# Slot attention, two expert layers and a gated running-average mixer

A Trainium2 kernel in raw Bass, and a series of changes to it. Each change is traced through the code, then its result is given.

Eight head pairs run as `body` calls: pair 0, a loop of four pairs that also run the 64 routed experts, a loop of two combine pairs that gather expert rows into `yg` and add them into `acc`, and a last pair. SP loads weights, ACT copies out their high parts, Pool subtracts these to get the low parts, takes powers and issues the gathers, PE multiplies and transposes, ACT and DVE empty PSUM and do the elementwise work. The two banks `G` alternate between uses, with `s_gfull`, `s_gD` and `s_gA` handing them over. A tail then computes the `wqkv` product, running sums over tokens, and dense expert passes through `w_hi` and `w_lo`, tracked by the counters of a `Dense` object. Only semaphore waits order one engine against another, and `link` makes DVE wait for its own instruction.

## The inputs

The reference program's inputs, by name, type and shape:

~~~text
L0_attn_hidden_states: float32 [1, 1024, 256]
L0_attn_Wq: float32 [256, 1024]
L0_attn_Wk: float32 [256, 1024]
L0_attn_Wv: float32 [256, 2048]
L0_attn_Wg: float32 [256, 2048]
L0_attn_Ws: float32 [256, 1024]
L0_attn_Wo: float32 [2048, 256]
L0_attn_g_norm_weight: float32 [128]
L0_ffn_gate_w: float32 [64, 256]
L0_ffn_w13: float32 [64, 256, 256]
L0_ffn_w2: float32 [64, 256, 128]
L1_attn_w_qkv: float32 [768, 256]
L1_attn_w_swiglu: float32 [2048, 256]
L1_attn_w_out: float32 [256, 1024]
L1_ffn_gate_w: float32 [256, 32]
L1_ffn_wg: float32 [32, 256, 96]
L1_ffn_wu: float32 [32, 256, 96]
L1_ffn_wd: float32 [32, 96, 256]
L1_ffn_sg: float32 [256, 192]
L1_ffn_su: float32 [256, 192]
L1_ffn_sd: float32 [192, 256]
~~~

## The kernel

This version passes the check below. Parts that the changes do not touch are left out, as marked.

~~~python
from contextlib import ExitStack
import concourse.bass as bass
from concourse import mybir
F32, F32R, I32 = mybir.dt.float32, mybir.dt.float32r, mybir.dt.int32
ALU = mybir.AluOpType
ACT = mybir.ActivationFunctionType
AX = mybir.AxisListType.X
P = 128
T, D = 1024, 256
TT = T // P
KD = D // P
NP = 8
HALF = T // 2
EPS_LN, EPS_O, EPS_RMS = 1e-5, 1e-5, 1.1920929e-07
E0, TOP0, F0 = 64, 8, 128
E1, TOP1, F1, SH = 32, 6, 96, 2
ESW = 8
WROW = 4 * P + D
CAP, HC = 192, 96
JUNK = E0 * CAP
LISTED = JUNK + T * TOP0
STEPS = 16
EXPERT_PAIRS = E0 // STEPS
EP = E0 + 4
IDX = 2 * (E0 + 6)
RING = 4
USES = [("tr", 8, "A"), ("v", 4, "A"), ("s", 2, "D"), ("k", 2, "A"), ("q", 2, "D"), ("pvT", 2, "D"),
        ("oT", 4, "D"), ("wo", 4, "D"), ("g", 4, "D")]
LAST_USES = [("tr", 8, "A"), ("v", 4, "A"), ("pvT", 2, "D"), ("oT", 4, "D"), ("wo", 4, "D"), ("g", 4, "D"),
# ... lines 30 to 36 left out
FIRST_USE, TAKEN_BY = laid_out(USES)
LAST_FIRST, LAST_TAKEN_BY = laid_out(LAST_USES)
NG, NGD, NGA = len(TAKEN_BY), TAKEN_BY.count("D"), TAKEN_BY.count("A")
PRO, PRO_D, PRO_A = 6, 4, 2
PASSES = ((1, 0), (0, 1), (0, 0))
# ... lines 42 to 46 left out
    def at(self, per, k):
        v = self.off * per + k
        return v if isinstance(self.j, int) else self.j * per + v
    def use(self, name, i=0):
        return (LAST_FIRST if self.last else FIRST_USE)[name] + i
    def full(self, n):
        return self.at(NG, PRO + n + 1)
# ... lines 54 to 67 left out
def build(nc, x, wqks, wvg, wo, gnw, gate0, w0, wqkv, wsw, gate1, w1, out):
    listed = nc.dram_tensor("listed", (LISTED, 1), I32, kind="Internal").ap()
    xn_rows = nc.dram_tensor("xn_rows", (T, D), F32, kind="Internal").ap()
    y_rows = nc.dram_tensor("y_rows", (JUNK + 1, D), F32, kind="Internal").ap()
    ctx = ExitStack()
    with ctx:
        def sb(name, *shape, dt=F32, stack=ctx):
            return stack.enter_context(nc.sbuf_tensor(name, [P, *shape], dt))
        def sem(name):
            return ctx.enter_context(nc.semaphore(name))
        bank = [ctx.enter_context(nc.psum_tensor(f"bank{i}", [P, 512], F32)) for i in range(8)]
        G = bank[0:2]
        SC, OUT, ST = bank[2], bank[3], bank[4]
        XT, GU, YB = bank[5], bank[6], bank[7]
# ... lines 82 to 172 left out
        thq, thT, wcT = v_sb, gT, oT
        h_f32 = kT[:].rearrange("p (a t) -> p a t", a=2)
        wk, wv = o_sb, o_n
        kvT = qbd[:].rearrange("p (k c) h t -> p k (c h t)", k=KD)
        wcum = pbd[:].rearrange("p (k c) h t -> p k (c h t)", k=KD)
        kvcum = ker[:].rearrange("p c a t -> p (c a t)")[:, 0:KD * T].rearrange("p (k t) -> p k t", k=KD)
        yT = kvcum
        names = """s_x s_c s_pool s_dve s_var s_rstd s_xn s_xT s_xTe s_lg s_sh s_ex s_comb s_gw s_wqks s_wvg s_wo s_wos
            s_gfull s_gD s_gA s_e s_eb s_rT s_sc s_mask s_out s_okD s_oA s_st s_stc s_sub s_pv s_th s_sq s_ms s_pw s_on
            s_att s_chosen s_rank s_slot s_xnd s_zero s_scat s_listed s_listf s_lT s_idx s_flag s_flagi
            s_T s_Te s_gus s_sl s_hs s_ys s_ye s_cadd s_w8
            s_qkv s_qkve s_qsq s_qms s_qpw s_thw s_wvv s_t3 s_t3e s_yT s_rqk s_done s_gates s_tick s_wh s_wl s_xh s_xl s_half s_yc""".split()
        (s_x, s_c, s_pool, s_dve, s_var, s_rstd, s_xn, s_xT, s_xTe, s_lg, s_sh, s_ex, s_comb, s_gw, s_wqks, s_wvg, s_wo,
         s_wos, s_gfull, s_gD, s_gA, s_e, s_eb, s_rT, s_sc, s_mask, s_out, s_okD, s_oA, s_st, s_stc, s_sub, s_pv, s_th,
         s_sq, s_ms, s_pw, s_on, s_att, s_chosen, s_rank, s_slot, s_xnd, s_zero, s_scat, s_listed, s_listf, s_lT, s_idx,
         s_flag, s_flagi, s_T, s_Te, s_gus, s_sl, s_hs, s_ys, s_ye, s_cadd, s_w8,
         s_qkv, s_qkve, s_qsq, s_qms, s_qpw, s_thw, s_wvv, s_t3, s_t3e, s_yT, s_rqk, s_done, s_gates, s_tick, s_wh, s_wl, s_xh, s_xl, s_half, s_yc) = map(sem, names)
        s_we = [sem(f"s_we{i}") for i in range(RING)]
        s_xg = [sem(f"s_xg{i}") for i in range(RING)]
        s_yst = [sem(f"s_yst{i}") for i in range(2)]
        s_yg = [sem(f"s_yg{i}") for i in range(2)]
        fall, dense = Dense(sem, "fall"), Dense(sem, "dense")
        block = ctx.enter_context(nc.Block())
        def score_bank(pair, m):
            return SC if pair.experts or m % 2 == 0 else XT
        def pair_bodies(eng, body):
            with eng.Fori(0, EXPERT_PAIRS) as j:
                body(Pair(j, 1, experts=True))
            with eng.Fori(0, 2) as j:
                body(Pair(j, 1 + EXPERT_PAIRS, combine=True))
            body(Pair(0, NP - 1))
        @block.sync
        def _(sp):
            sp.dma_start(acc[:], x.rearrange("(c p) d -> p c d", p=P)).then_inc(s_x, 16)
            sp.dma_start(wqks_sb[:], wqks[0]).then_inc(s_wqks, 16)
            sp.dma_start(gate0_sb[:], gate0).then_inc(dense.w[0], 16)
            sp.dma_start(gnw_sb[:], gnw).then_inc(s_gw, 16)
            sp.dma_start(gate1_sb[:], gate1).then_inc(dense.w[1], 16)
            sp.wait_ge(s_c, 9)
            sp.dma_start(listed[0:JUNK, :].rearrange("(a b) o -> a (b o)", a=P), zero_i[:]).then_inc(s_zero, 16)
            sp.dma_start(y_rows[JUNK:JUNK + 1, :], pbd[0:1, 0, :, :].rearrange("p a b -> p (a b)")).then_inc(s_zero, 16)
            sp.wait_ge(s_xn, TT)
            sp.dma_start(xn_rows.rearrange("(c p) d -> p c d", p=P), xn[:]).then_inc(s_xnd, 16)
            for e in range(RING):
                sp.dma_start(wex[:, e, :], w0[e]).then_inc(s_we[e], 16)
            def body(pair):
                if not pair.last:
                    sp.wait_ge(s_wl, pair.at(2, 1))
                    sp.wait_ge(s_wqks, pair.at(16, 16))
                    sp.dma_start(wqks_sb[:], wqks[pair.j + (pair.off + 1)]).then_inc(s_wqks, 16)
                if not pair.first:
                    if pair.last:
                        sp.wait_ge(s_wl, pair.at(2, 0))
                    sp.wait_ge(s_wvg, pair.at(16, 0))
                sp.dma_start(wvg_sb[:], wvg[pair.j + pair.off]).then_inc(s_wvg, 16)
                if not pair.first:
                    sp.wait_ge(s_wos, pair.at(1, 0))
                    sp.wait_ge(s_wo, pair.at(16, 0))
                sp.dma_start(wo_raw[:], wo[pair.j + pair.off]).then_inc(s_wo, 16)
                if pair.experts:
                    j = pair.j
                    for s in range(STEPS):
                        sp.wait_ge(s_ye, j * STEPS + (s + 2))
                        rows = y_rows[bass.ds(j * (STEPS * CAP) + s * CAP, CAP), :]
                        sp.dma_start(rows.rearrange("(h p) d -> p h d", h=2), y_sb[0:HC, s % 2, :, :]).then_inc(s_yst[s % 2], 16)
                        sp.wait_ge(s_we[s % RING], j * 64 + (s // RING + 1) * 16)
                        sp.dma_start(wex[:, s % RING, :], w0[j * STEPS + (s + RING)]).then_inc(s_we[s % RING], 16)
            body(Pair(0, 0))
            sp.wait_ge(s_scat, 16 * TT * TOP0)
            sp.dma_start(list_i[:], listed[0:P * HC, :].rearrange("(r p) o -> r (p o)", p=HC)).then_inc(s_listed, 16)
            pair_bodies(sp, body)
            def dense_loads(dn, w, u0, ne, f):
                with sp.Fori(0, ne // 2) as j:
                    for b in range(2):
                        sp.wait_ge(dn.lo, j * 2 + (u0 // 2 + b + 1))
                        sp.wait_ge(dn.w[b], j * 16 + (u0 // 4 + 1) * 16)
                        sp.dma_start(wex[:, b, 0:4 * f + D], w[j * 2 + b]).then_inc(dn.w[b], 16)
            for e in range(RING):
                sp.wait_ge(s_we[e], 16 * (EP // RING))
            for i in range(2):
                sp.wait_ge(s_yg[i], 16 * TOP0 * TT // 2)
            sp.wait_ge(s_cadd, 1 + TT * TOP0)
            sp.wait_ge(s_flagi, 1)
            over = sp.value_load(over_i[0:1, 0:1], min_val=0, max_val=1)
            with sp.If(over > 0):
                for b in range(2):
                    sp.dma_start(wex[:, b, :], w0[b]).then_inc(fall.w[b], 16)
                    sp.wait_ge(fall.w[b], 16)
                dense_loads(fall, w0, 0, E0, F0)
                sp.wait_ge(fall.acc, 2 + 2 * E0)
            sp.dma_start(wqkv_sb, wqkv.rearrange("p k n -> p (k n)")).then_inc(s_gw, 16)
            dense_loads(dense, w1, 0, E1 + SH, F1)
            dense_loads(dense, wsw, 2 * (E1 + SH), ESW, P)
            sp.wait_ge(dense.acc, 2 + 2 * (E1 + SH + ESW))
            sp.dma_start(out.rearrange("(c p) d -> p c d", p=P), acc[:]).then_inc(s_done, 16)
            sp.wait_ge(s_done, 16)
        @block.gpsimd
        def _(pool):
# ... lines 271 to 293 left out
            def ln_power(n):
                pool.wait_ge(s_var, n + 1)
                g.tensor_tensor(rstd[:], veps[:], neg_half[:, 0:TT], ALU.pow).then_inc(s_rstd, 1)
# ... lines 297 to 300 left out
            def split_lo(raw, hi, lo, made):
                pool.wait_ge(s_wh, made)
                g.tensor_tensor(lo[:], raw[:], hi[:], ALU.subtract).then_inc(s_wl, 1)
# ... lines 304 to 322 left out
            def body(pair):
# ... lines 324 to 337 left out
                if pair.experts:
# ... lines 339 to 341 left out
                    pool.sem_inc(s_tick, 1)
                    g.tensor_copy(stage[:], idx[:, bass.ds(j * 32 + 2 * (RING + 1), 32)]).then_inc(s_idx, 1)
                    pool.wait_ge(s_idx, j + 3)
                for s in range(STEPS):
                    if pair.experts:
# ... lines 347 to 357 left out
            def combine_body(pair):
                j = pair.j
                keep_e(pair)
                pool.wait_ge(s_cadd, j * 32 + 1)
                pool.sem_inc(s_tick, 1)
                g.tensor_copy(stage[:].rearrange("p (a b) -> p a b", b=8), row_i[:, bass.ds(j * 4, 4), :]).then_inc(s_idx, 1)
                pool.wait_ge(s_idx, j + 3 + EXPERT_PAIRS)
                pool.sem_inc(s_tick, 1)
                for q in range(4):
                    if q >= 2:
                        pool.wait_ge(s_cadd, j * 32 + (8 * (q - 1) + 1))
                        pool.sem_inc(s_tick, 1)
                    for k in range(8):
                        g.indirect_dma_start(yg[:, q % 2, k, :], None, y_rows,
                                             bass.IndirectOffsetOnAxis(ap=stage[:, 8 * q + k:8 * q + k + 1], axis=0)
                                             ).then_inc(s_yg[q % 2], 16)
                    if q == 0:
                        split_lo(wvg_sb, wvg_hi, wvg_lo, pair.at(2, 2))
                        split_lo(wqks_sb, wqks_hi, wqks_lo, pair.at(2, 3))
                        power(pair)
                scale_wo(pair)
            body(Pair(0, 0))
            pool.wait_ge(s_idx, 1)
            g.tensor_copy(stage[:], idx[:, 0:32]).then_inc(s_idx, 1)
            pool.wait_ge(s_idx, 2)
            pool.wait_ge(s_xnd, 16)
            for e in range(RING + 1):
                if e == RING:
# ... lines 386 to 402 left out
            body(Pair(0, NP - 1))
            pool.wait_ge(s_ms, NP)
            g.tensor_tensor(pw[:], ss[:], neg_half[:], ALU.pow).then_inc(s_pw, 1)
            def split_weights(dn, u0, ne, f):
                with pool.Fori(0, ne // 2) as j:
                    for b in range(2):
                        pool.wait_ge(dn.hi, j * 2 + (u0 // 2 + b + 1))
                        n = 4 * f + D
                        g.tensor_tensor(w_lo[b][:, 0:n], wex[:, b, 0:n], w_hi[b][:, 0:n], ALU.subtract).then_inc(dn.lo, 1)
            pool.sem_inc(fall.lo, 2)
            pool.sem_inc(dense.lo, 2)
            pool.wait_ge(s_att, 1)
            over = pool.value_load(over_i[0:1, 0:1], min_val=0, max_val=1)
            with pool.If(over > 0):
                split_weights(fall, 0, E0, F0)
            ln_power(1)
            ln_power(2)
            pool.wait_ge(s_qms, 1)
            g.tensor_tensor(pw[:], ss[:], neg_half[:], ALU.pow).then_inc(s_qpw, 1)
            split_weights(dense, 0, E1 + SH, F1)
            split_weights(dense, 2 * (E1 + SH), ESW, P)
        @block.tensor
        def _(pe):
# ... lines 426 to 430 left out
            def transposed_tokens(n):
                for i in range(4):
                    pe.wait_ge(s_xn, n * TT + 2 * i + 2)
                    for c in range(2):
                        for k in range(KD):
                            o = (c * KD + k) * P
                            last = tr(bank[4 + i][:, o:o + P], xn[:, 2 * i + c, k * P:(k + 1) * P], ident[:])
                    last.then_inc(s_xT, 1)
            def logits(n, gate, ne):
                pe.wait_ge(s_xTe, 4 * n + 4)
                for c in range(TT):
                    for k in range(KD):
                        last = mm(bank[3][:, c * ne:(c + 1) * ne], xnT[:, k, c * P:(c + 1) * P], gate[:, k, :],
                                  start=k == 0, stop=k == KD - 1)
                last.then_inc(s_lg, 1)
                pe.wait_ge(s_xh, 4 * n + 4)
            def g_free(pair, n):
                if n >= 2:
                    who, value = pair.taken(n - 2)
                    pe.wait_ge(s_gD if who == "D" else s_gA, value)
                else:
                    pe.wait_ge(s_gD, pair.at(NGD, PRO_D - 1 + n))
            def split_product(o, terms):
                for i, (lhs, rhs) in enumerate(terms):
                    last = mm(o, lhs, rhs, start=i == 0, stop=i == len(terms) - 1)
                return last
# ... lines 457 to 502 left out
            def output_product(pair, ot, wo_name):
                end = 1 if ot == "oT_end" else 0
                pe.wait_ge(s_on, pair.at(1, end))
                for i in range(4):
                    n = pair.use(ot, i)
                    g_free(pair, n)
                    for c in range(2):
                        for h in range(2):
                            o = (h * 2 + c) * P
                            last = tr(G[n % 2][:, o:o + P], o_n[:, 2 * i + c, h * P:(h + 1) * P], ident[:])
                    last.then_inc(s_gfull, 1)
                pe.wait_ge(s_wos, pair.at(1, end))
                for i in range(4):
                    n = pair.use(wo_name, i)
                    g_free(pair, n)
                    pe.wait_ge(s_gD, pair.taken(pair.use(ot, i))[1])
                    for c in range(2):
                        for h in range(2):
                            t = (2 * i + c) * P
                            last = mm(G[n % 2][:, c * D:(c + 1) * D], oT[:, h, t:t + P], wo_sb[:, h, :],
                                      start=h == 0, stop=h == 1)
                    last.then_inc(s_gfull, 1)
            def body(pair):
                j = pair.j
                pe.wait_ge(s_rT, pair.at(TT, TT))
                pe.wait_ge(s_gA, pair.at(NGA, PRO_A))
                pe.wait_ge(s_gD, pair.at(NGD, PRO_D))
                for c in range(TT):
                    n = pair.use("tr", c)
                    g_free(pair, n)
                    for i, src in enumerate((kT, eT, rT)):
                        last = tr(G[n % 2][:, i * P:(i + 1) * P], src[:, c * P:(c + 1) * P], ident[:])
                    last.then_inc(s_gfull, 1)
                def scores(m, lhs, rhs):
                    before = m if pair.experts else m - 1
                    if not (pair.first and before <= 0):
                        pe.wait_ge(s_mask, pair.at(16, before))
                    if m == 0 and not pair.first and not pair.experts:
                        pe.wait_ge(s_Te, E0 + 2)
                    mm(score_bank(pair, m)[:, 0:2 * P], lhs, rhs, start=True, stop=True).then_inc(s_sc, 1)
                def out_free(m):
                    if m == 0:
                        if not pair.first:
                            pe.wait_ge(s_oA, pair.at(8, 0))
                    elif m <= 8:
                        pe.wait_ge(s_okD, pair.at(8, m))
                    else:
                        pe.wait_ge(s_oA, pair.at(8, m - 8))
                def expert_front(s):
                    tokens_T((s + 2) % RING, j * 128 + ((s + 2) // RING + 1) * 32, s % 2, j * STEPS + (s + 2))
# ... lines 553 to 662 left out
            def dense_pass(dn, tok_hi, tok_lo, u0, ne, f):
                def gate_up(j, u, b, hf):
                    pe.wait_ge(dn.h, j * 4 + (u0 + u + 1))
                    if hf == 0:
                        pe.wait_ge(dn.lo, j * 2 + ((u0 + u) // 2 + 3))
                    q = (u % 2) * 2
                    half = slice(hf * HALF, (hf + 1) * HALF)
                    terms = [(w, t, k) for w, t in ((w_lo[b], tok_hi), (w_hi[b], tok_lo), (w_hi[b], tok_hi))
                             for k in range(KD)]
                    for gu in range(2):
                        for i, (w, t, k) in enumerate(terms):
                            o = (gu * KD + k) * f
                            last = mm(bank[q + gu][0:f, :], w[:, o:o + f], t[:, k, half],
                                      start=i == 0, stop=i == len(terms) - 1)
                    last.then_inc(dn.gu, 1)
                def down(j, u, b):
                    pe.wait_ge(dn.h, j * 4 + (u0 + u + 3))
                    pe.wait_ge(dn.acc, j * 4 + (u0 + u + 1))
                    terms = ((h_lo, w_hi[b]), (h_hi, w_lo[b]), (h_hi, w_hi[b]))
                    for c in range(4):
                        yb = bank[4 + (u % 2) * 2 + c // 2]
                        for i, (h, w) in enumerate(terms):
                            last = mm(yb[:, (c % 2) * D:(c % 2 + 1) * D], h[0:f, u % 2, c * P:(c + 1) * P],
                                      w[0:f, 4 * f:4 * f + D], start=i == 0, stop=i == len(terms) - 1)
                    last.then_inc(dn.y, 1)
                gate_up(0, 0, 0, 0)
                def units(j, last):
                    for u in range(4):
                        if u < 3:
                            gate_up(j, u + 1, (u + 1) // 2, (u + 1) % 2)
                        elif not last:
                            gate_up(j, 4, 0, 0)
                        down(j, u, u // 2)
                with pe.Fori(0, ne // 2 - 1) as j:
                    units(j, False)
                units(ne // 2 - 1, True)
            pe.wait_ge(s_att, 1)
            over = pe.value_load(over_i[0:1, 0:1], min_val=0, max_val=1)
            with pe.If(over > 0):
                pe.sem_inc(fall.y, 3)
                dense_pass(fall, xT_hi, xT_lo, 0, E0, F0)
            transposed_tokens(1)
            logits(1, gate1_sb, E1)
            pe.wait_ge(s_gw, 32)
            for c in range(TT):
                b0, b1 = (0, 1) if c % 2 == 0 else (2, 7)
                if c >= 2:
                    pe.wait_ge(s_qkve, c - 1)
                for k in range(KD):
                    mm(bank[b0][:], xnT[:, k, c * P:(c + 1) * P], wqkv_v[:, k, 0:512], start=k == 0, stop=k == KD - 1)
                for k in range(KD):
                    last = mm(bank[b1][:, 0:D], xnT[:, k, c * P:(c + 1) * P], wqkv_v[:, k, 512:768],
                              start=k == 0, stop=k == KD - 1)
                last.then_inc(s_qkv, 1)
            for i, (src, made) in enumerate(((thq, s_thw), (wk, s_thw), (wv, s_wvv))):
                pe.wait_ge(made, (8, 16, 1)[i])
                if i == 0:
                    pe.wait_ge(s_qkve, TT)
                for q in range(4):
                    n = 4 * i + q
                    if n >= 4:
                        pe.wait_ge(s_t3e, n - 3)
                    for k in range(KD):
                        for c in range(2):
                            o = (k * 2 + c) * P
                            last = tr(bank[n % 4][:, o:o + P], src[:, 2 * q + c, k * P:(k + 1) * P], ident[:])
                    last.then_inc(s_t3, 1)
            pe.wait_ge(s_t3e, 12)
            pe.wait_ge(s_comb, 1)
            dense_pass(dense, xT_hi, xT_lo, 0, E1 + SH, F1)
            pe.wait_ge(s_yc, 1 + 5 * ((E1 + SH) // 2 - 1))
            dense_pass(dense, y_hi, y_lo, 2 * (E1 + SH), ESW, P)
        @block.scalar
        def _(act):
            A = nc.scalar.activation
            copy = nc.scalar.copy
            def transposed_tokens(n):
                for i in range(4):
                    act.wait_ge(s_xT, 4 * n + i + 1)
                    made = bank[4 + i][:].rearrange("p (c k t) -> p k c t", c=2, k=KD)
                    for dst, done in ((xnT, s_xTe), (xT_hi, s_xh)):
                        copy(dst[:, :, 2 * i * P:(2 * i + 2) * P].rearrange("p k (c t) -> p k c t", c=2),
                             made).then_inc(done, 1)
            act.wait_ge(s_wqks, 16)
            copy(wqks_hi[:], wqks_sb[:]).then_inc(s_wh, 1)
            transposed_tokens(0)
            act.wait_ge(s_sh, 1)
# ... lines 750 to 760 left out
            def tokens_copied(par, t, free):
                act.wait_ge(s_T, t)
                if free is not None:
                    act.wait_ge(s_gus, free)
                copy(xgT[:, par, :, :], XT[:, 0:KD * CAP].rearrange("p (k t) -> p k t", k=KD)).then_inc(s_Te, 1)
            def silu_s(par, gu, free):
                act.wait_ge(s_gus, gu)
                if free is not None:
                    act.wait_ge(s_hs, free)
                A(sil_s[:, par, :], GU[:, 0:CAP], ACT.Tanh, scale=0.5).then_inc(s_sl, 1)
            def body(pair):
# ... lines 772 to 811 left out
                for i in range(4):
                    n = pair.use("g", i)
                    act.wait_ge(s_gfull, pair.full(n))
                    if i >= 2:
                        act.wait_ge(s_gD, pair.taken(n - 2)[1])
                    A(th[:, i % 2, :], G[n % 2][:], ACT.Tanh, scale=0.5).then_inc(s_th, 1)
                for c in range(TT):
                    if pair.experts:
                        expert_front(8 + c)
                    act.wait_ge(s_out, pair.at(16, 9 + c))
                    if c == 0:
                        act.wait_ge(s_gD, pair.taken(pair.use("g", 3))[1])
                    if c == 0 and not pair.first:
                        act.wait_ge(s_on, pair.at(1, 0))
                    copy(o_sb[:, c, :], OUT[:, 0:D])
                    for h in range(2):
                        A((ok[:, c, :], th_rows[:, c, :])[h], OUT[:, h * P:(h + 1) * P], ACT.Square,
                          accum_out=ss[:, 2 * c + h:2 * c + h + 1]
                          ).then_inc(*((s_half, 1) if h == 0 else (s_oA, 1)))
                    if c < TT - 1:
                        state(7 + c, sv_sb[:], ST[:, 0:D])
                    if pair.experts:
                        expert_back(8 + c)
            body(Pair(0, 0))
            tokens_copied(0, 1, None)
            silu_s(0, 1, None)
            tokens_copied(1, 2, None)
            pair_bodies(act, body)
            def dense_pass(dn, u0, ne, f):
                def weights_hi(j, e):
                    act.wait_ge(dn.w[e % 2], j * 16 + (u0 // 4 + e // 2 + 2) * 16)
                    act.wait_ge(dn.y, j * 4 + (u0 + 2 * e + 1))
                    n = 4 * f + D
                    copy(w_hi[e % 2][:, 0:n], wex[:, e % 2, 0:n]).then_inc(dn.hi, 1)
                def units(j, last):
                    for u in range(4):
                        act.wait_ge(dn.gu, j * 4 + (u0 + u + 1))
                        act.wait_ge(dn.h, j * 4 + (u0 + u + 1))
                        A(sil[0:f, u % 2, :], bank[(u % 2) * 2][0:f, :], ACT.Silu).then_inc(dn.sil, 1)
                        if u == 0 or (u == 2 and not last):
                            weights_hi(j, u // 2 + 1)
                weights_hi(0, 0)
                with act.Fori(0, ne // 2 - 1) as j:
                    units(j, False)
                units(ne // 2 - 1, True)
            act.wait_ge(s_att, 1)
            over = act.value_load(over_i[0:1, 0:1], min_val=0, max_val=1)
            with act.If(over > 0):
                dense_pass(fall, 0, E0, F0)
            transposed_tokens(1)
            act.wait_ge(s_lg, 2)
            A(prob[:, :, 0:E1], bank[3][:, 0:TT * E1].rearrange("p (c e) -> p c e", c=TT), ACT.Sigmoid).then_inc(s_ex, 1)
            for c in range(TT):
                b0, b1 = (0, 1) if c % 2 == 0 else (2, 7)
                act.wait_ge(s_qkv, c + 1)
                if c == 0:
                    act.wait_ge(s_rstd, 3)
                A(qkv_qk[:, c, :], bank[b0][:], ACT.Copy, scale=rstd[:, c:c + 1])
                for i, junk in enumerate((junk_q, junk_k)):
                    A(junk[:, c, :], bank[b0][:, i * D:(i + 1) * D], ACT.Square, scale=rstd[:, c:c + 1],
                      accum_out=ss[:, 2 * c + i:2 * c + i + 1])
                A(qkv_v[:, c, :], bank[b1][:, 0:D], ACT.Copy, scale=rstd[:, c:c + 1]).then_inc(s_qkve, 1)
            act.wait_ge(s_rqk, 1)
            for c in range(TT):
                A(thq[:, c, :], qkv_qk[:, c, 0:D], ACT.Tanh, scale=rs[:, c:c + 1]).then_inc(s_thw, 1)
            for c in range(TT):
                A(wk[:, c, :], qkv_qk[:, c, D:2 * D], ACT.Exp, scale=rs[:, TT + c:TT + c + 1]).then_inc(s_thw, 1)
            act.wait_ge(s_thw, 2 * TT)
            for i, dst in enumerate((thT, wcT, kvT)):
                for q in range(4):
                    n = 4 * i + q
                    act.wait_ge(s_t3, n + 1)
                    copy(dst[:, :, 2 * q * P:(2 * q + 2) * P],
                         bank[n % 4][:].rearrange("p (k t) -> p k t", k=KD)).then_inc(s_t3e, 1)
            dense_pass(dense, 0, E1 + SH, F1)
            dense_pass(dense, 2 * (E1 + SH), ESW, P)
        @block.vector
        def _(dve):
            V = nc.vector
            links = {"base": 0, "n": 0}
            def link(ins):
                links["n"] += 1
                ins.then_inc(s_dve, 1)
                dve.wait_ge(s_dve, links["base"] + links["n"])
            def wide(col, n):
                return col.unsqueeze(2).broadcast_to([P, col.shape[1], n])
# ... lines 898 to 926 left out
            def clip_s(wait, bk, hf):
                dve.wait_ge(s_gfull, wait)
                V.tensor_scalar(sclip[:, hf * HALF:(hf + 1) * HALF], bk[:], 32.0, -32.0,
                                ALU.min, ALU.max).then_inc(s_gD, 1)
# ... lines 931 to 937 left out
            def running_sum():
                link(V.tensor_tensor_scan(zT[:], ones[:], eT[:], 0.0, ALU.mult, ALU.add))
            def reciprocal_z(c):
                V.reciprocal(rT[:, c * P:(c + 1) * P], zT[:, c * P:(c + 1) * P]).then_inc(s_rT, 1)
# ... lines 942 to 996 left out
            def gate_and_add(pair, ot, wo_name):
                for i in range(4):
                    n = pair.use(ot, i)
                    dve.wait_ge(s_gfull, pair.full(n))
                    t = 2 * i * P
                    V.tensor_tensor(oT[:, :, t:t + 2 * P], G[n % 2][:].rearrange("p (h t) -> p h t", h=2),
                                    gT[:, :, t:t + 2 * P], ALU.mult).then_inc(s_gD, 1)
                for i in range(4):
                    n = pair.use(wo_name, i)
                    dve.wait_ge(s_gfull, pair.full(n))
                    a = acc[:, 2 * i:2 * i + 2, :]
                    V.tensor_tensor(a, a, G[n % 2][:].rearrange("p (c d) -> p c d", c=2), ALU.add).then_inc(s_gD, 1)
# ... lines 1009 to 1013 left out
            def normalise(pair, k):
                dve.wait_ge(s_pw, pair.at(1, k))
                link(V.tensor_tensor(sc16[:], pw[:], rs[:], ALU.mult))
                V.tensor_tensor(o_n[:].rearrange("p c (h v) -> p (c h) v", h=2),
                                o_sb[:].rearrange("p c (h v) -> p (c h) v", h=2),
                                wide(sc16[:], P), ALU.mult).then_inc(s_on, 1)
            def slot_weights(first, n):
                for k in range(first, first + n):
# ... lines 1022 to 1026 left out
            def body(pair):
                j = pair.j
                def mask(m):
                    dve.wait_ge(s_sc, pair.at(16, m + 1))
                    if m >= 2:
                        dve.wait_ge(s_out, pair.at(16, m - 1))
                    V.tensor_tensor(masked[:, m % 2, :], score_bank(pair, m)[:, 0:2 * P],
                                    causal[:].rearrange("p a b -> p (a b)"), ALU.mult).then_inc(s_mask, 1)
                def expert_back(s):
                    dve.wait_ge(s_ys, j * STEPS + (s + 2))
                    dve.wait_ge(s_yst[s % 2], j * (8 * 16) + (s // 2 + 1) * 16)
                    V.tensor_copy(y_sb[0:HC, s % 2, :, :], YB[0:HC, :].rearrange("p (h d) -> p h d", h=2)).then_inc(s_ye, 1)
                    expert_h((s + 1) % 2, j * STEPS + (s + 2), j * STEPS + (s + 1), j * STEPS + (s + 2))
                def add_results(first, n):
                    for i in range(first, first + n):
                        q, k, t = i // TOP0, i % TOP0, j * 4 + i // TOP0
                        if k == 0:
                            dve.wait_ge(s_yg[q % 2], j * 256 + (q // 2 + 1) * 128)
                        dve.wait_ge(s_cadd, j * 32 + (i + 1))
                        a = acc[:, bass.ds(t, 1), :]
                        V.scalar_tensor_tensor(a, yg[:, q % 2, k:k + 1, :], w8[:, bass.ds(t, 1), k], a,
                                               ALU.mult, ALU.add).then_inc(s_cadd, 1)
                mask(0)
                for c in range(TT):
                    if c < TT - 1:
                        mask(c + 1)
                    dve.wait_ge(s_out, pair.at(16, c + 1))
                    V.tensor_tensor(ok[:, c, :], OUT[:, 0:P], ker[:, c, 2, :], ALU.mult).then_inc(s_okD, 1)
                    if pair.experts:
                        expert_back(c)
                    if pair.first:
                        slot_weights(c, 1)
                    if c == 1 and not pair.first:
                        root_mean_square(pair, 0)
                dve.wait_ge(s_okD, pair.at(8, 8))
                slots = ok[:].rearrange("p c (h m) -> p (c h) m", h=2)
                link(V.tensor_reduce(mx[:], slots, AX, ALU.max))
                V.tensor_tensor(slots, slots, wide(mx[:], 64), ALU.subtract).then_inc(s_sub, 1)
                if pair.combine:
                    add_results(0, TOP0)
                if not pair.last:
                    for hf in range(2):
                        n = pair.use("s", hf)
                        clip_s(pair.full(n), G[n % 2], hf)
                if not pair.first:
                    normalise(pair, 0)
                dve.wait_ge(s_pv, pair.at(1, 1))
                link(V.tensor_reduce(sm[:], pv[:].rearrange("p c (h m) -> p (c h) m", h=2), AX, ALU.add))
                link(V.reciprocal(rs[:], sm[:]))
                if not pair.last:
                    for hf in range(2):
                        n = pair.use("q", hf)
                        place_q(pair.full(n), G[n % 2], hf)
                for i in range(2):
                    n = pair.use("pvT", i)
                    dve.wait_ge(s_gfull, pair.full(n))
                    for h in range(2):
                        r = slice(64 * h, 64 * h + 64)
                        last = V.tensor_tensor(pbd[r, 4 * i:4 * i + 4, h, :],
                                               G[n % 2][r, :].rearrange("p (c t) -> p c t", c=4),
                                               rT[r, i * HALF:(i + 1) * HALF].rearrange("p (c t) -> p c t", c=4), ALU.mult)
                    last.then_inc(s_gD, 1)
                if pair.first:
                    for n in range(pair.use("oT"), pair.use("g")):
                        dve.wait_ge(s_gfull, pair.full(n))
                        V.tensor_copy(mv[:, n - pair.use("oT"), 0:1], G[n % 2][:, 0:1]).then_inc(s_gD, 1)
                else:
                    gate_and_add(pair, "oT", "wo")
                if not pair.last:
                    dve.wait_ge(s_e, pair.at(1, 2))
                    running_sum()
                for i in range(4):
                    n = pair.use("g", i)
                    h, hf = i // 2, i % 2
                    dve.wait_ge(s_th, pair.at(4, i + 1))
                    V.scalar_tensor_tensor(gT[:, h, hf * HALF:(hf + 1) * HALF], th[:, i % 2, :], 1.0,
                                           G[n % 2][:], ALU.add, ALU.mult).then_inc(s_gD, 1)
                mask(8)
                for c in range(TT):
# ... lines 1106 to 1113 left out
                if pair.last:
                    root_mean_square(pair, 1)
                    normalise(pair, 1)
                    gate_and_add(pair, "oT_end", "wo_end")
                    dve.wait_ge(s_gD, pair.taken(pair.use("wo_end", 3))[1])
            def looped(rounds, make):
                start = links["base"] + links["n"]
# ... lines 1121 to 1126 left out
            def make_experts(j, pair=False):
                return Pair(j, 1, experts=True) if pair else "experts"
            def make_combine(j, pair=False):
                return Pair(j, 1 + EXPERT_PAIRS, combine=True) if pair else "combine"
            LINKS = {"experts": 7, "combine": 7}
# ... lines 1132 to 1145 left out
            def dense_pass(dn, comb, u0, ne, f, beside=None):
                def make_h(j, u):
                    dve.wait_ge(dn.sil, j * 4 + (u0 + u + 1))
                    dve.wait_ge(dn.y, j * 4 + (u0 + u + 2))
                    V.tensor_tensor(h_f32[0:f, u % 2, :], sil[0:f, u % 2, :], bank[(u % 2) * 2 + 1][0:f, :],
                                    ALU.mult).then_inc(dn.made, 1)
                    dve.wait_ge(dn.made, j * 8 + (2 * (u0 + u) + 1))
                    V.tensor_copy(h_hi[0:f, u % 2, :], h_f32[0:f, u % 2, :]).then_inc(dn.made, 1)
                    dve.wait_ge(dn.made, j * 8 + (2 * (u0 + u) + 2))
                    V.tensor_tensor(h_lo[0:f, u % 2, :], h_f32[0:f, u % 2, :], h_hi[0:f, u % 2, :],
                                    ALU.subtract).then_inc(dn.h, 1)
                def add(j, u):
                    dve.wait_ge(dn.y, j * 4 + (u0 + u + 4))
                    dve.wait_ge(dn.acc, j * 4 + (u0 + u + 1))
                    for c in range(4):
                        yb = bank[4 + (u % 2) * 2 + c // 2][:, (c % 2) * D:(c % 2 + 1) * D]
                        t = (u % 2) * 4 + c
                        if comb is not None:
                            last = V.scalar_tensor_tensor(acc[:, t, :], yb, comb[:, t, bass.ds(j * 2 + u // 2, 1)],
                                                          acc[:, t, :], ALU.mult, ALU.add)
                        else:
                            last = V.tensor_tensor(acc[:, t, :], acc[:, t, :], yb, ALU.add)
                    last.then_inc(dn.acc, 1)
                def units(j, last):
                    for u in range(4):
                        if u < 3 or not last:
                            make_h(j, u + 1)
                        add(j, u)
                        if beside and not last:
                            beside(j, u)
                make_h(0, 0)
                with dve.Fori(0, ne // 2 - 1) as j:
                    units(j, False)
                units(ne // 2 - 1, True)
# ... lines 1180 to 1205 left out
            link(V.tensor_tensor(comb1[:, :, 0:E1], comb1[:, :, 0:E1],
                                 rsum[:].unsqueeze(2).broadcast_to([P, TT, E1]), ALU.mult))
            V.memset(comb1[:, :, E1:E1 + SH], 1.0).then_inc(s_comb, 1)
            dve.wait_ge(s_qkve, TT)
            V.tensor_scalar(ss[:], ss[:], 1.0 / D, EPS_RMS, ALU.mult, ALU.add).then_inc(s_qms, 1)
            dve.wait_ge(s_qpw, 1)
            pqk = pw[:].rearrange("p (c a) -> p a c", a=2)
            V.tensor_scalar(rs[:, 0:TT], pqk[:, 0, :], 0.5, None, ALU.mult)
            V.tensor_copy(rs[:, TT:2 * TT], pqk[:, 1, :]).then_inc(s_rqk, 1)
            dve.wait_ge(s_thw, 2 * TT)
            V.tensor_tensor(wv[:], wk[:], qkv_v, ALU.mult).then_inc(s_wvv, 1)
            for k in range(KD):
                dve.wait_ge(s_t3e, 8)
                V.tensor_tensor_scan(wcum[:, k, :], ones[:], wcT[:, k, :], 0.0, ALU.mult, ALU.add)
            for k in range(KD):
                dve.wait_ge(s_t3e, 12)
                last = V.tensor_tensor_scan(kvcum[:, k, :], ones[:], kvT[:, k, :], 0.0, ALU.mult, ALU.add)
            link(last)
            V.tensor_scalar(wcum, wcum, 1e-6, 2.0, ALU.add, ALU.mult).then_inc(s_yc, 1)
            wcum_row, kv_row, thT_row, y_hi_row, y_lo_row = (
                buf.rearrange("p k t -> p (k t)") for buf in (wcum, kvcum, thT, y_hi, y_lo))
            NY = KD * T // ((E1 + SH) // 2 - 1)
            def y_step(j, u):
                a = bass.ds(j * NY, NY)
                dve.wait_ge(s_yc, j * 5 + (u + 1))
                if u == 0:
                    V.reciprocal(wcum_row[:, a], wcum_row[:, a]).then_inc(s_yc, 1)
                elif u == 1:
                    V.tensor_tensor(kv_row[:, a], kv_row[:, a], wcum_row[:, a], ALU.mult).then_inc(s_yc, 1)
                elif u == 2:
                    V.scalar_tensor_tensor(kv_row[:, a], thT_row[:, a], 1.0, kv_row[:, a], ALU.add,
                                           ALU.mult).then_inc(s_yc, 1)
                else:
                    V.tensor_copy(y_hi_row[:, a], kv_row[:, a]).then_inc(s_yc, 1)
                    dve.wait_ge(s_yc, j * 5 + 5)
                    V.tensor_tensor(y_lo_row[:, a], kv_row[:, a], y_hi_row[:, a], ALU.subtract).then_inc(s_yc, 1)
            dense_pass(dense, comb1, 0, E1 + SH, F1, y_step)
            dense_pass(dense, None, 2 * (E1 + SH), ESW, P)
def kernel(**inputs):
# ... lines 1245 to 1248 left out
    def by_k(w):
        return w.reshape(KD, P, -1).transpose(1, 0, 2)
    def by_pair(w):
        return w.reshape(KD, P, NP, -1).transpose(2, 1, 0, 3)
# ... lines 1253 to 1282 left out
    for name, array in arrays.items():
        given[f"in_{name}"] = np.ascontiguousarray(array)
        args.append(nc.dram_tensor(f"in_{name}", array.shape, mybir.dt.from_np(array.dtype), kind="ExternalInput").ap())
    args.append(nc.dram_tensor("result", (T, D), F32, kind="ExternalOutput").ap())
# ... lines 1287 to 1290 left out
~~~

## The check

Each version is built for the chip and then run in the instruction-level simulator with its race detector on. The run must end, and the outputs must be finite and agree with the reference within bounds. A version can fail by a data race (a PSUM bank conflict among them), a semaphore race, a deadlock, NaN or inf, wrong values, a read of memory that it has not written, or a refusal by the build. The simulator fills memory that was never written with NaN and refuses most reads of bytes that still belong to an earlier tile.

## Change 1, to the kernel above

This one passes the check and is taken as given; a later change starts from it.

~~~diff
--- before.py
+++ after.py
@@ -415,6 +415,9 @@
             over = pool.value_load(over_i[0:1, 0:1], min_val=0, max_val=1)
             with pool.If(over > 0):
                 split_weights(fall, 0, E0, F0)
+            for k in range(KD):
+                pool.wait_ge(s_wh, 2 * NP + k + 1)
+                g.tensor_tensor(w_lo[k][:, 0:3 * D], wqkv_v[:, k, :], w_hi[k][:, 0:3 * D], ALU.subtract).then_inc(s_wl, 1)
             ln_power(1)
             ln_power(2)
             pool.wait_ge(s_qms, 1)
@@ -524,11 +527,11 @@
                     last.then_inc(s_gfull, 1)
             def body(pair):
                 j = pair.j
-                pe.wait_ge(s_rT, pair.at(TT, TT))
                 pe.wait_ge(s_gA, pair.at(NGA, PRO_A))
                 pe.wait_ge(s_gD, pair.at(NGD, PRO_D))
                 for c in range(TT):
                     n = pair.use("tr", c)
+                    pe.wait_ge(s_rT, pair.at(TT, c + 1))
                     g_free(pair, n)
                     for i, src in enumerate((kT, eT, rT)):
                         last = tr(G[n % 2][:, i * P:(i + 1) * P], src[:, c * P:(c + 1) * P], ident[:])
@@ -703,22 +706,21 @@
                 dense_pass(fall, xT_hi, xT_lo, 0, E0, F0)
             transposed_tokens(1)
             logits(1, gate1_sb, E1)
-            pe.wait_ge(s_gw, 32)
+            pe.wait_ge(s_wl, 2 * NP + KD)
+            pe.wait_ge(s_xl, 8)
             for c in range(TT):
                 b0, b1 = (0, 1) if c % 2 == 0 else (2, 7)
                 if c >= 2:
                     pe.wait_ge(s_qkve, c - 1)
-                for k in range(KD):
-                    mm(bank[b0][:], xnT[:, k, c * P:(c + 1) * P], wqkv_v[:, k, 0:512], start=k == 0, stop=k == KD - 1)
-                for k in range(KD):
-                    last = mm(bank[b1][:, 0:D], xnT[:, k, c * P:(c + 1) * P], wqkv_v[:, k, 512:768],
-                              start=k == 0, stop=k == KD - 1)
+                for o, cols in ((bank[b0][:], slice(0, 2 * D)), (bank[b1][:, 0:D], slice(2 * D, 3 * D))):
+                    last = split_product(o, [((xT_hi, xT_lo)[a][:, k, c * P:(c + 1) * P], (w_hi, w_lo)[b][k][:, cols])
+                                             for a, b in PASSES for k in range(KD)])
                 last.then_inc(s_qkv, 1)
             for i, (src, made) in enumerate(((thq, s_thw), (wk, s_thw), (wv, s_wvv))):
-                pe.wait_ge(made, (8, 16, 1)[i])
                 if i == 0:
                     pe.wait_ge(s_qkve, TT)
                 for q in range(4):
+                    pe.wait_ge(made, (2 * q + 2, 2 * q + 10, q + 1)[i])
                     n = 4 * i + q
                     if n >= 4:
                         pe.wait_ge(s_t3e, n - 3)
@@ -837,27 +839,30 @@
             silu_s(0, 1, None)
             tokens_copied(1, 2, None)
             pair_bodies(act, body)
+            def weights_hi(dn, u0, f, j, e):
+                act.wait_ge(dn.w[e % 2], j * 16 + (u0 // 4 + e // 2 + 2) * 16)
+                act.wait_ge(dn.y, j * 4 + (u0 + 2 * e + 1))
+                n = 4 * f + D
+                copy(w_hi[e % 2][:, 0:n], wex[:, e % 2, 0:n]).then_inc(dn.hi, 1)
             def dense_pass(dn, u0, ne, f):
-                def weights_hi(j, e):
-                    act.wait_ge(dn.w[e % 2], j * 16 + (u0 // 4 + e // 2 + 2) * 16)
-                    act.wait_ge(dn.y, j * 4 + (u0 + 2 * e + 1))
-                    n = 4 * f + D
-                    copy(w_hi[e % 2][:, 0:n], wex[:, e % 2, 0:n]).then_inc(dn.hi, 1)
                 def units(j, last):
                     for u in range(4):
                         act.wait_ge(dn.gu, j * 4 + (u0 + u + 1))
                         act.wait_ge(dn.h, j * 4 + (u0 + u + 1))
                         A(sil[0:f, u % 2, :], bank[(u % 2) * 2][0:f, :], ACT.Silu).then_inc(dn.sil, 1)
                         if u == 0 or (u == 2 and not last):
-                            weights_hi(j, u // 2 + 1)
-                weights_hi(0, 0)
+                            weights_hi(dn, u0, f, j, u // 2 + 1)
                 with act.Fori(0, ne // 2 - 1) as j:
                     units(j, False)
                 units(ne // 2 - 1, True)
             act.wait_ge(s_att, 1)
             over = act.value_load(over_i[0:1, 0:1], min_val=0, max_val=1)
             with act.If(over > 0):
+                weights_hi(fall, 0, F0, 0, 0)
                 dense_pass(fall, 0, E0, F0)
+            act.wait_ge(s_gw, 32)
+            for k in range(KD):
+                copy(w_hi[k][:, 0:3 * D], wqkv_v[:, k, :]).then_inc(s_wh, 1)
             transposed_tokens(1)
             act.wait_ge(s_lg, 2)
             A(prob[:, :, 0:E1], bank[3][:, 0:TT * E1].rearrange("p (c e) -> p c e", c=TT), ACT.Sigmoid).then_inc(s_ex, 1)
@@ -871,6 +876,7 @@
                     A(junk[:, c, :], bank[b0][:, i * D:(i + 1) * D], ACT.Square, scale=rstd[:, c:c + 1],
                       accum_out=ss[:, 2 * c + i:2 * c + i + 1])
                 A(qkv_v[:, c, :], bank[b1][:, 0:D], ACT.Copy, scale=rstd[:, c:c + 1]).then_inc(s_qkve, 1)
+            weights_hi(dense, 0, F1, 0, 0)
             act.wait_ge(s_rqk, 1)
             for c in range(TT):
                 A(thq[:, c, :], qkv_qk[:, c, 0:D], ACT.Tanh, scale=rs[:, c:c + 1]).then_inc(s_thw, 1)
@@ -884,6 +890,7 @@
                     copy(dst[:, :, 2 * q * P:(2 * q + 2) * P],
                          bank[n % 4][:].rearrange("p (k t) -> p k t", k=KD)).then_inc(s_t3e, 1)
             dense_pass(dense, 0, E1 + SH, F1)
+            weights_hi(dense, 2 * (E1 + SH), P, 0, 0)
             dense_pass(dense, 2 * (E1 + SH), ESW, P)
         @block.vector
         def _(dve):
@@ -1212,8 +1219,10 @@
             pqk = pw[:].rearrange("p (c a) -> p a c", a=2)
             V.tensor_scalar(rs[:, 0:TT], pqk[:, 0, :], 0.5, None, ALU.mult)
             V.tensor_copy(rs[:, TT:2 * TT], pqk[:, 1, :]).then_inc(s_rqk, 1)
-            dve.wait_ge(s_thw, 2 * TT)
-            V.tensor_tensor(wv[:], wk[:], qkv_v, ALU.mult).then_inc(s_wvv, 1)
+            for q in range(4):
+                two = slice(2 * q, 2 * q + 2)
+                dve.wait_ge(s_thw, TT + 2 * q + 2)
+                V.tensor_tensor(wv[:, two, :], wk[:, two, :], qkv_v[:, two, :], ALU.mult).then_inc(s_wvv, 1)
             for k in range(KD):
                 dve.wait_ge(s_t3e, 8)
                 V.tensor_tensor_scan(wcum[:, k, :], ones[:], wcT[:, k, :], 0.0, ALU.mult, ALU.add)
~~~

## Change 2, to the kernel above

~~~diff
--- before.py
+++ after.py
@@ -719,6 +719,7 @@
                 if i == 0:
                     pe.wait_ge(s_qkve, TT)
                 for q in range(4):
+                    pe.wait_ge(made, (2 * q + 2, 2 * q + 10, q + 1)[i])
                     n = 4 * i + q
                     if n >= 4:
                         pe.wait_ge(s_t3e, n - 3)
~~~

The change adds, inside the `q` loop of the tensor engine's `thq`, `wk` and `wv` transposes, a wait on `made` with a count that grows with `q`. Two things are to be checked: whether `s_wvv` is incremented often enough for each count asked of it, and whether `s_thw` can reach its counts before the scalar engine needs `s_t3`.

`V.tensor_tensor(wv[:], wk[:], qkv_v, ALU.mult).then_inc(s_wvv, 1)` raises `s_wvv` once, to 1. At `i == 2` the new tuple asks `s_wvv` for `q + 1`, that is 1, 2, 3 and 4. PE passes `q == 0` and issues its ninth `s_t3`; at `q == 1` it needs 2 and stops.

The scalar engine's two loops give `s_thw` 8 + 8 increments, held only by `s_rqk`, and both stand before its first wait on `s_t3`. The counts 2 to 8 and 10 to 16 are all reached, so this place holds.

With nine `s_t3`, ACT makes nine copies and stops at `act.wait_ge(s_t3, n + 1)` for 10. `s_t3e` stays at 9, so DVE stays at `dve.wait_ge(s_t3e, 12)`. ACT never enters `dense_pass(dense, 0, E1 + SH, F1)`, so `dense.hi` stays 0 and Pool waits for 1. `dense.lo` keeps the 2 of `pool.sem_inc(dense.lo, 2)`, and SP's second trip wants 3. No engine left can raise `s_wvv`, so the program deadlocks.

Verdict: it deadlocks.

Result: the version deadlocked.

~~~text
DeadlockException: Deadlock detected!
simulate(): machine quiescent with 12 timeline(s) still parked — deadlock:
  The program has branches, so an instruction said to be still to come may never run.
  Core 0: PE is stuck at I-3945 (EventSemaphore, just before kernel.py:729): s_wvv (Sem166) is 1 and must be >= 2. Everything found on this core that adds to it has run; DVE I-7392 (TensorTensor, kernel.py:1217) is the last in program order.
  Core 0: SP is stuck at I-7890 (FusedRegOps, just before kernel.py:249): dense_lo (Sem210) is 2 and must be >= 3. PL I-1278 (TensorTensor, kernel.py:411) would add 1, but PL is stuck at it; 3 more instructions would add to it.
[cut]
~~~

## Change 3, on top of change 1

~~~diff
--- before.py
+++ after.py
@@ -176,21 +176,22 @@
         kvT = qbd[:].rearrange("p (k c) h t -> p k (c h t)", k=KD)
         wcum = pbd[:].rearrange("p (k c) h t -> p k (c h t)", k=KD)
         kvcum = ker[:].rearrange("p c a t -> p (c a t)")[:, 0:KD * T].rearrange("p (k t) -> p k t", k=KD)
-        yT = kvcum
         names = """s_x s_c s_pool s_dve s_var s_rstd s_xn s_xT s_xTe s_lg s_sh s_ex s_comb s_gw s_wqks s_wvg s_wo s_wos
-            s_gfull s_gD s_gA s_e s_eb s_rT s_sc s_mask s_out s_okD s_oA s_st s_stc s_sub s_pv s_th s_sq s_ms s_pw s_on
+            s_gfull s_gD s_gA s_e s_eb s_rT s_sc s_mask s_out s_okD s_oA s_st s_stc s_sub s_pv s_th s_ms s_pw s_on
             s_att s_chosen s_rank s_slot s_xnd s_zero s_scat s_listed s_listf s_lT s_idx s_flag s_flagi
             s_T s_Te s_gus s_sl s_hs s_ys s_ye s_cadd s_w8
-            s_qkv s_qkve s_qsq s_qms s_qpw s_thw s_wvv s_t3 s_t3e s_yT s_rqk s_done s_gates s_tick s_wh s_wl s_xh s_xl s_half s_yc""".split()
+            s_qkv s_qkve s_qms s_qpw s_thw s_wvv s_t3 s_t3e s_rqk s_done s_gates s_tick s_wh s_wl s_xh s_xl
+            s_half s_yc""".split()
         (s_x, s_c, s_pool, s_dve, s_var, s_rstd, s_xn, s_xT, s_xTe, s_lg, s_sh, s_ex, s_comb, s_gw, s_wqks, s_wvg, s_wo,
          s_wos, s_gfull, s_gD, s_gA, s_e, s_eb, s_rT, s_sc, s_mask, s_out, s_okD, s_oA, s_st, s_stc, s_sub, s_pv, s_th,
-         s_sq, s_ms, s_pw, s_on, s_att, s_chosen, s_rank, s_slot, s_xnd, s_zero, s_scat, s_listed, s_listf, s_lT, s_idx,
+         s_ms, s_pw, s_on, s_att, s_chosen, s_rank, s_slot, s_xnd, s_zero, s_scat, s_listed, s_listf, s_lT, s_idx,
          s_flag, s_flagi, s_T, s_Te, s_gus, s_sl, s_hs, s_ys, s_ye, s_cadd, s_w8,
-         s_qkv, s_qkve, s_qsq, s_qms, s_qpw, s_thw, s_wvv, s_t3, s_t3e, s_yT, s_rqk, s_done, s_gates, s_tick, s_wh, s_wl, s_xh, s_xl, s_half, s_yc) = map(sem, names)
+         s_qkv, s_qkve, s_qms, s_qpw, s_thw, s_wvv, s_t3, s_t3e, s_rqk, s_done, s_gates, s_tick, s_wh, s_wl, s_xh, s_xl,
+         s_half, s_yc) = map(sem, names)
         s_we = [sem(f"s_we{i}") for i in range(RING)]
         s_xg = [sem(f"s_xg{i}") for i in range(RING)]
         s_yst = [sem(f"s_yst{i}") for i in range(2)]
-        s_yg = [sem(f"s_yg{i}") for i in range(2)]
+        s_yg = [sem(f"s_yg{i}") for i in range(4)]
         fall, dense = Dense(sem, "fall"), Dense(sem, "dense")
         block = ctx.enter_context(nc.Block())
         def score_bank(pair, m):
@@ -249,8 +250,8 @@
                         sp.dma_start(wex[:, b, 0:4 * f + D], w[j * 2 + b]).then_inc(dn.w[b], 16)
             for e in range(RING):
                 sp.wait_ge(s_we[e], 16 * (EP // RING))
-            for i in range(2):
-                sp.wait_ge(s_yg[i], 16 * TOP0 * TT // 2)
+            for i in range(4):
+                sp.wait_ge(s_yg[i], 16 * TOP0 * TT // 4)
             sp.wait_ge(s_cadd, 1 + TT * TOP0)
             sp.wait_ge(s_flagi, 1)
             over = sp.value_load(over_i[0:1, 0:1], min_val=0, max_val=1)
@@ -364,13 +365,13 @@
                 pool.wait_ge(s_idx, j + 3 + EXPERT_PAIRS)
                 pool.sem_inc(s_tick, 1)
                 for q in range(4):
-                    if q >= 2:
-                        pool.wait_ge(s_cadd, j * 32 + (8 * (q - 1) + 1))
-                        pool.sem_inc(s_tick, 1)
-                    for k in range(8):
+                    for k in range(TOP0):
+                        if q >= 2 and k % 4 == 0:
+                            pool.wait_ge(s_cadd, j * 32 + (TOP0 * (q - 2) + k + 5))
+                            pool.sem_inc(s_tick, 1)
                         g.indirect_dma_start(yg[:, q % 2, k, :], None, y_rows,
                                              bass.IndirectOffsetOnAxis(ap=stage[:, 8 * q + k:8 * q + k + 1], axis=0)
-                                             ).then_inc(s_yg[q % 2], 16)
+                                             ).then_inc(s_yg[2 * (q % 2) + k // 4], 16)
                     if q == 0:
                         split_lo(wvg_sb, wvg_hi, wvg_lo, pair.at(2, 2))
                         split_lo(wqks_sb, wqks_hi, wqks_lo, pair.at(2, 3))
@@ -1047,8 +1048,8 @@
                 def add_results(first, n):
                     for i in range(first, first + n):
                         q, k, t = i // TOP0, i % TOP0, j * 4 + i // TOP0
-                        if k == 0:
-                            dve.wait_ge(s_yg[q % 2], j * 256 + (q // 2 + 1) * 128)
+                        if k % 4 == 0:
+                            dve.wait_ge(s_yg[2 * (q % 2) + k // 4], j * 128 + (q // 2 + 1) * 64)
                         dve.wait_ge(s_cadd, j * 32 + (i + 1))
                         a = acc[:, bass.ds(t, 1), :]
                         V.scalar_tensor_tensor(a, yg[:, q % 2, k:k + 1, :], w8[:, bass.ds(t, 1), k], a,
@@ -1070,7 +1071,7 @@
                 link(V.tensor_reduce(mx[:], slots, AX, ALU.max))
                 V.tensor_tensor(slots, slots, wide(mx[:], 64), ALU.subtract).then_inc(s_sub, 1)
                 if pair.combine:
-                    add_results(0, TOP0)
+                    add_results(0, TOP0 // 2)
                 if not pair.last:
                     for hf in range(2):
                         n = pair.use("s", hf)
@@ -1102,6 +1103,8 @@
                 if not pair.last:
                     dve.wait_ge(s_e, pair.at(1, 2))
                     running_sum()
+                if pair.combine:
+                    add_results(TOP0 // 2, TOP0 // 2)
                 for i in range(4):
                     n = pair.use("g", i)
                     h, hf = i // 2, i % 2
~~~

The change tracks the gathers into `yg` by half rows on four `s_yg` semaphores, moves the second half of the first `add_results` behind `running_sum`, and removes unused names. Two things are to be checked: whether each gather's `s_cadd` wait covers the last read of the `yg` slots it overwrites, and whether the `acc` updates of `gate_and_add` are complete before the moved `add_results` reads them.

Add `i` of trip `j` waits for `s_cadd` at `32j + i + 1` and raises it by one. A gather with `q >= 2` overwrites the slots that row `q - 2` filled; the last reader of slots `k` to `k + 3` is add `8(q - 2) + k + 3`, which leaves `32j + 8(q - 2) + k + 5`. `pool.wait_ge(s_cadd, j * 32 + (TOP0 * (q - 2) + k + 5))` asks exactly that, once per four gathers. Rows 0 and 1 are covered by `pool.wait_ge(s_cadd, j * 32 + 1)`. A half row adds 4 × 16 = 64 to its own `s_yg`, its successor cannot start before the adds, and SP's total of 256 is two trips of 128. Pool's wait at `q == 2`, `k == 4` now hangs on adds that stand behind `gate_and_add`, but `split_lo` and `power` come before it, and `output_product` asks `s_wos` only for `pair.at(1, 0)`, the earlier pairs' `scale_wo`, so no circle closes.

`gate_and_add` ends with four in-place adds on `acc`. Combine pairs are 5 and 6, never last, so `running_sum()` follows, and its `link` waits for the scan's own `s_dve`. The Trainium skill's PSUM page gives VectorE a strict FIFO queue, so the scan completes behind those four adds, and the moved `add_results` reads finished rows.

Verdict: it passes the check.

Result: the version passed the check.

## Change 4, on top of change 3

~~~diff
--- before.py
+++ after.py
@@ -176,18 +176,17 @@
         kvT = qbd[:].rearrange("p (k c) h t -> p k (c h t)", k=KD)
         wcum = pbd[:].rearrange("p (k c) h t -> p k (c h t)", k=KD)
         kvcum = ker[:].rearrange("p c a t -> p (c a t)")[:, 0:KD * T].rearrange("p (k t) -> p k t", k=KD)
+        yT = kvcum
         names = """s_x s_c s_pool s_dve s_var s_rstd s_xn s_xT s_xTe s_lg s_sh s_ex s_comb s_gw s_wqks s_wvg s_wo s_wos
             s_gfull s_gD s_gA s_e s_eb s_rT s_sc s_mask s_out s_okD s_oA s_st s_stc s_sub s_pv s_th s_ms s_pw s_on
             s_att s_chosen s_rank s_slot s_xnd s_zero s_scat s_listed s_listf s_lT s_idx s_flag s_flagi
             s_T s_Te s_gus s_sl s_hs s_ys s_ye s_cadd s_w8
-            s_qkv s_qkve s_qms s_qpw s_thw s_wvv s_t3 s_t3e s_rqk s_done s_gates s_tick s_wh s_wl s_xh s_xl
-            s_half s_yc""".split()
+            s_qkv s_qkve s_qms s_qpw s_thw s_wvv s_t3 s_t3e s_rqk s_done s_gates s_tick s_wh s_wl s_xh s_xl s_half s_yc""".split()
         (s_x, s_c, s_pool, s_dve, s_var, s_rstd, s_xn, s_xT, s_xTe, s_lg, s_sh, s_ex, s_comb, s_gw, s_wqks, s_wvg, s_wo,
          s_wos, s_gfull, s_gD, s_gA, s_e, s_eb, s_rT, s_sc, s_mask, s_out, s_okD, s_oA, s_st, s_stc, s_sub, s_pv, s_th,
          s_ms, s_pw, s_on, s_att, s_chosen, s_rank, s_slot, s_xnd, s_zero, s_scat, s_listed, s_listf, s_lT, s_idx,
          s_flag, s_flagi, s_T, s_Te, s_gus, s_sl, s_hs, s_ys, s_ye, s_cadd, s_w8,
-         s_qkv, s_qkve, s_qms, s_qpw, s_thw, s_wvv, s_t3, s_t3e, s_rqk, s_done, s_gates, s_tick, s_wh, s_wl, s_xh, s_xl,
-         s_half, s_yc) = map(sem, names)
+         s_qkv, s_qkve, s_qms, s_qpw, s_thw, s_wvv, s_t3, s_t3e, s_rqk, s_done, s_gates, s_tick, s_wh, s_wl, s_xh, s_xl, s_half, s_yc) = map(sem, names)
         s_we = [sem(f"s_we{i}") for i in range(RING)]
         s_xg = [sem(f"s_xg{i}") for i in range(RING)]
         s_yst = [sem(f"s_yst{i}") for i in range(2)]
@@ -1076,6 +1075,8 @@
                     for hf in range(2):
                         n = pair.use("s", hf)
                         clip_s(pair.full(n), G[n % 2], hf)
+                if pair.combine:
+                    add_results(TOP0 // 2, TOP0 // 2)
                 if not pair.first:
                     normalise(pair, 0)
                 dve.wait_ge(s_pv, pair.at(1, 1))
@@ -1103,8 +1104,6 @@
                 if not pair.last:
                     dve.wait_ge(s_e, pair.at(1, 2))
                     running_sum()
-                if pair.combine:
-                    add_results(TOP0 // 2, TOP0 // 2)
                 for i in range(4):
                     n = pair.use("g", i)
                     h, hf = i // 2, i % 2
~~~

The change moves the second `add_results(TOP0 // 2, TOP0 // 2)` from behind `running_sum` to between `clip_s` and `normalise`, and restores the `yT` alias and the longer name lines. Two things are to be checked: whether the gathers counted by `s_yg[1]` can finish without anything vector does later, and whether the moved `acc` updates are complete before `gate_and_add` reads `acc`.

The gathers with `q == 0` and `k` from 4 to 7 raise `s_yg[1]` by 4 × 16, the 64 per half row that `add_results` awaits. Pool issues them in the same `k` loop directly behind `k` 0 to 3; the `s_cadd` wait inside that loop needs `q >= 2`, and `split_lo` and `power` come after the loop. Vector has already passed `add_results(0, TOP0 // 2)`, which needed the first four. The next four therefore need nothing that vector does from `clip_s` onwards, and the wait ends.

The moved adds, `i` 4 to 7, write `acc` row `4j`, each ordered by `s_cadd`. Combine pairs are not first, so `normalise(pair, 0)` comes next, and its `link(V.tensor_tensor(sc16[:], pw[:], rs[:], ALU.mult))` holds vector until that later instruction is complete. VectorE's queue is strict FIFO by the Trainium skill's PSUM page, so the adds before it are complete too. `gate_and_add` stands behind this link and two more, and reads finished rows. The name `yT` issues no instruction.

Verdict: it passes the check.

Result: the version passed the check.
